# A change to a kernel

A Trainium2 kernel in raw Bass for eight cores. Each change is traced through the code before it is run; then its result is given, and at the end why.

## The inputs

The reference program's inputs, by name, type and shape, before any split over the cores:

~~~text
x: float32 [2, 2048, 512]
ctx_768: float32 [2, 77, 384]
L0_xattn_norm_g: float32 [512]
L0_xattn_norm_b: float32 [512]
L0_xattn_tnorm_g: float32 [384]
L0_xattn_tnorm_b: float32 [384]
L0_xattn_Wq: float32 [512, 512]
L0_xattn_bq: float32 [512]
L0_xattn_Wk: float32 [384, 512]
L0_xattn_bk: float32 [512]
L0_xattn_Wv: float32 [384, 512]
L0_xattn_bv: float32 [512]
L0_ffn_U1: float32 [512, 128]
L0_ffn_V1: float32 [128, 2048]
L0_ffn_b1: float32 [2048]
L0_ffn_U2: float32 [2048, 128]
L0_ffn_V2: float32 [128, 512]
L0_ffn_b2: float32 [512]
~~~

## The kernel

This version passes the check below.

~~~python
from contextlib import ExitStack
import numpy as np
import concourse.bass as bass
from concourse import mybir
ALU = mybir.AluOpType
ACT = mybir.ActivationFunctionType
AX = mybir.AxisListType
F32 = mybir.dt.float32
F32R = mybir.dt.float32r
P = 128
CORES = 8
EPS = 1e-5
HEADS = 16
DMA = 16
VECS = (("ng", 4), ("nb", 4), ("tg", 3), ("tb", 3), ("bq", 4), ("bk", 4), ("b1", 16))
def xattn_ffn(nc, x, ctx, vecs, rows, Wq, Wk, Wv, U1, V1, U2, V2, out):
    TB, D = x.shape
    N, L = ctx.shape
    F = V1.shape[1]
    RANK = V2.shape[0]
    HD = D // HEADS
    DC, LC, FC, TT = D // P, L // P, F // P, TB // P
    J = P // HD
    G = HEADS // J
    TH = TB // 2
    FP = FC // 2
    SCALE = float(HD) ** -0.5
    RING = 3
    HOLD = 3
    assert TB == 512 and D == 512 and RANK == P and J == 4 and DC == G
    with ExitStack() as stack:
        def sb(name, shape, dt=F32):
            return stack.enter_context(nc.sbuf_tensor(name, shape, dt))
        def sem(name):
            return stack.enter_context(nc.semaphore(name))
        xs = sb("xs", [P, TT, D])
        xn = sb("xn", [P, TT, D])
        x1 = sb("x1", [P, TT, D])
        xt = sb("xt", [P, DC, TB])
        wq = sb("wq", [P, G, DC * P])
        xth = sb("xth", [P, DC, TH], F32R)
        xtl = sb("xtl", [P, DC, TH], F32R)
        wqs = sb("wqs", [P, 2, G, DC * P], F32R)
        wk = sb("wk", [P, LC, D])
        wv = sb("wv", [P, LC, D])
        u1 = sb("u1", [P, DC, RANK])
        u1_chunks = sb("u1_chunks", [P, RANK])
        v1 = sb("v1", [P, F])
        u2 = sb("u2", [P, FC, RANK])
        v2 = sb("v2", [P, D])
        qh = sb("qh", [P, G, TB], F32R)
        ql = sb("ql", [P, G, TB], F32R)
        kf = sb("kf", [P, G, N])
        kbd = sb("kbd", [P, G, J * N], F32R)
        kh = sb("kh", [P, G, N], F32R)
        kl = sb("kl", [P, G, N], F32R)
        c_raw = sb("c_raw", [N, L])
        c_nrm = sb("c_nrm", [N, L])
        c_t = sb("c_t", [P, LC, N])
        vs = sb("vs", [N, D])
        ones = sb("ones", [N, G, HD])
        w = sb("w", [N, 2, HEADS, TH])
        yt = sb("yt", [P, 2, G, TH])
        mid = sb("mid", [P, 2, TB], F32R)
        mid2 = sb("mid2", [P, 2, TB], F32R)
        v2s = sb("v2s", [P, 2, D], F32R)
        v1s = sb("v1s", [P, 2, F], F32R)
        row_v = sb("row_v", [N, D])
        row_o = sb("row_o", [P, D])
        vec = sb("vec", [P, sum(n for _, n in VECS)])
        ident = sb("ident", [P, P])
        select_raw = sb("select_raw", [P, G])
        mhalf = sb("mhalf", [P, 2])
        inv_d = sb("inv_d", [P, 1])
        bks = sb("bks", [P, G])
        table = sb("table", [P, 1])
        mneg = sb("mneg", [P, TT, P])
        mneg_t = sb("mneg_t", [P, TB], F32R)
        select = sb("select", [P, G, N], F32R)
        rinv = sb("rinv", [P, TT, HEADS])
        cst = sb("cst", [N, 6]); cmv = sb("cmv", [N, 2]); cvar = sb("cvar", [N, 1]); crs = sb("crs", [N, 1])
        st1 = sb("st1", [P, TT, 6]); mv1 = sb("mv1", [P, TT, 2]); var1 = sb("var1", [P, TT]); rs1 = sb("rs1", [P, TT])
        st2 = sb("st2", [P, TT, 6]); mv2 = sb("mv2", [P, TT, 2]); var2 = sb("var2", [P, TT]); rs2 = sb("rs2", [P, TT])
        y = xn
        u2s = wqs[:].rearrange("p s g (f r) -> p s (g f) r", r=RANK)
        hs = (qh, ql)
        x1b = xn
        x1t = xt
        sums = wk[:, 0, :].rearrange("p (a t) -> p a t", a=2)
        p_sb, mid_f = wk[:, 1, :], wk[:, 2, :]
        h = wv[:, 0:2, :]
        xo = xs
        col, at = {}, 0
        for name, n in VECS:
            col[name] = vec[:, at:at + n]
            at += n
        quad = stack.enter_context(nc.psum_tensor("quad", [P, J, 512], F32))
        high = [stack.enter_context(nc.psum_tensor(f"bank{i}", [P, 512], F32))[:] for i in range(J, 8)]
        bank = [quad[:, i, :] for i in range(J)] + high
        ctx_bank, key_bank, val_bank, mean_bank = bank[5], bank[4], bank[6], bank[5]
        turn_bank = [bank[0:2], bank[4:6]]
        q_bank = [[bank[6], bank[7], bank[6], bank[7]], [bank[7], bank[6], bank[7], bank[6]]]
        max_bank = [bank[0:4], [bank[4], bank[5], bank[4], bank[5]]]
        turned_max = [bank[0], bank[7]]
        y_bank = [[bank[4], bank[5]], [bank[5], bank[0]]]
        sum_bank = [bank[6], bank[6]]
        yb_bank = [[bank[7], bank[4]], [bank[3], bank[0]]]
        back_bank = [[bank[1], bank[2]], [bank[5], bank[3]]]
        p_bank = [bank[7], bank[0]]
        rsb_bank = [bank[1], bank[5]]
        h_bank = [bank[4], bank[7], bank[1]]
        u2_bank = [bank[2], bank[6]]
        out_bank = [bank[3], bank[0], bank[5], bank[2]]
        ctx_in = sem("ctx_in"); vec_in = sem("vec_in"); rowv_in = sem("rowv_in"); rowo_in = sem("rowo_in")
        x_in = [sem(f"x_in{t}") for t in range(TT)]
        wq_in = [sem(f"wq_in{g}") for g in range(G)]
        wk_in = [sem(f"wk_in{c}") for c in range(LC)]
        wv_in = sem("wv_in"); u1_in = sem("u1_in"); v1_in = sem("v1_in"); u2_in = sem("u2_in"); v2_in = sem("v2_in")
        out_done = sem("out_done")
        consts = sem("consts"); ident_done = sem("ident_done"); zeroed = sem("zeroed"); ones_done = sem("ones_done")
        select_sum = sem("select_sum"); select_done = sem("select_done")
        ctx_step = sem("ctx_step"); ctx_rstd = sem("ctx_rstd"); ctx_norm = sem("ctx_norm")
        ct_full = sem("ct_full"); ct_done = sem("ct_done")
        st1_done = sem("st1_done"); mv1_done = sem("mv1_done"); ln1_var = sem("ln1_var"); ln1_rstd = sem("ln1_rstd")
        norm_done = sem("norm_done"); xt_full = sem("xt_full"); xt_act = sem("xt_act"); xt_dve = sem("xt_dve")
        xth_done = sem("xth_done"); xtl_done = sem("xtl_done"); wq_hi = sem("wq_hi"); wq_lo = sem("wq_lo")
        k_full = sem("k_full"); bks_done = sem("bks_done"); kf_done = sem("kf_done")
        kh_done = sem("kh_done"); kbd_dve = sem("kbd_dve"); kbd_act = sem("kbd_act"); kl_done = sem("kl_done")
        v_full = sem("v_full"); v_done = sem("v_done")
        u1_sum = sem("u1_sum"); mean_full = sem("mean_full"); u1_done = sem("u1_done")
        q_full = sem("q_full"); q_hi = sem("q_hi"); q_lo = sem("q_lo")
        max_full = sem("max_full"); max_done = sem("max_done"); mt_full = sem("mt_full"); mt_done = sem("mt_done")
        sc_full = sem("sc_full"); exp_done = sem("exp_done")
        y_full = sem("y_full"); sum_full = sem("sum_full"); yt_done = sem("yt_done"); sums_done = sem("sums_done")
        sb_full = sem("sb_full"); yb_full = sem("yb_full"); rinv_done = sem("rinv_done"); div_done = sem("div_done")
        x1_done = sem("x1_done"); st2_done = sem("st2_done"); mv2_done = sem("mv2_done")
        ln2_var = sem("ln2_var"); ln2_rstd = sem("ln2_rstd"); rsb_full = sem("rsb_full")
        back_full = sem("back_full"); x1t_done = sem("x1t_done")
        p_full = sem("p_full"); p_copy = sem("p_copy"); mid_f_done = sem("mid_f_done"); mid_hi = sem("mid_hi")
        mid_done = sem("mid_done")
        v1_hi = sem("v1_hi"); v1_lo = sem("v1_lo"); u2_hi = sem("u2_hi"); u2_lo = sem("u2_lo")
        h_full = sem("h_full"); gelu_done = sem("gelu_done"); h_hi_act = sem("h_hi_act"); h_hi_dve = sem("h_hi_dve")
        h_lo = sem("h_lo"); h_used = sem("h_used")
        mid2_hi = sem("mid2_hi"); mid2_done = sem("mid2_done"); v2_hi = sem("v2_hi"); v2_lo = sem("v2_lo"); x1b_done = sem("x1b_done"); out_full = sem("out_full"); out_sum = sem("out_sum")
        def half_cols(half):
            return slice(TH * half, TH * (half + 1))
        def tile_cols(t):
            return slice(P * t, P * (t + 1))
        block = stack.enter_context(nc.Block())
        @block.sync
        def _(sp):
            sp.dma_start(c_raw[:], ctx).then_inc(ctx_in, DMA)
            for t in range(2):
                sp.dma_start(xs[:, t, :], x[P * t:P * (t + 1), :]).then_inc(x_in[t], DMA)
            sp.dma_start(vec[:], vecs).then_inc(vec_in, DMA)
            for c in range(LC):
                sp.dma_start(wk[:, c, :], Wk[:, c, :]).then_inc(wk_in[c], DMA)
            for g in range(G):
                sp.dma_start(wq[:, g, :], Wq[g]).then_inc(wq_in[g], DMA)
            for t in range(2, TT):
                sp.dma_start(xs[:, t, :], x[P * t:P * (t + 1), :]).then_inc(x_in[t], DMA)
            sp.dma_start(wv[:], Wv).then_inc(wv_in, DMA)
            sp.dma_start(row_v[:], rows[:, 0:D].to_broadcast([N, D])).then_inc(rowv_in, DMA)
            sp.dma_start(u1[:], U1).then_inc(u1_in, DMA)
            sp.dma_start(v1[:], V1).then_inc(v1_in, DMA)
            sp.dma_start(u2[:], U2).then_inc(u2_in, DMA)
            sp.dma_start(v2[:], V2).then_inc(v2_in, DMA)
            sp.dma_start(row_o[:], rows[:, D:2 * D].to_broadcast([P, D])).then_inc(rowo_in, DMA)
            for t in range(TT):
                sp.wait_ge(out_sum, t + 1)
                sp.dma_start(out[P * t:P * (t + 1), :], xo[:, t, :]).then_inc(out_done, DMA)
            sp.wait_ge(out_done, DMA * TT)
        @block.tensor
        def _(pe):
            def warm_up(n):
                pe.wait_ge(ident_done, 1)
                for _ in range(n):
                    pe.matmul(bank[7][:, 0:P], ident[:], ident[:], start=True, stop=True)
            def turn_context():
                pe.wait_ge(ctx_norm, 1)
                for c in range(LC):
                    mm = pe.transpose(ctx_bank[:, N * c:N * (c + 1)], c_nrm[:, P * c:P * (c + 1)], ident[0:N, 0:N])
                mm.then_inc(ct_full, 1)
            def turn(t):
                half, i = divmod(t, 2)
                pe.wait_ge(norm_done, t + 1)
                if t == 2:
                    pe.wait_ge(ct_done, LC)
                    pe.wait_ge(kf_done, 1)
                for c in range(DC):
                    o = turn_bank[half][c // 2]
                    at = TH * (c % 2) + P * i
                    mm = pe.transpose(o[:, at:at + P], xn[:, t, P * c:P * (c + 1)], ident[:])
                    if c % 2 == 1:
                        mm.then_inc(xt_full, 1)
            def keys(c):
                pe.wait_ge(wk_in[c], DMA)
                pe.wait_ge(ct_done, c + 1)
                for g in range(G):
                    mm = pe.matmul(key_bank[:, N * g:N * (g + 1)], wk[:, c, P * g:P * (g + 1)], c_t[:, c, :],
                                   start=(c == 0 and g == 0), stop=(c == LC - 1 and g == G - 1))
                if c == LC - 1:
                    mm.then_inc(k_full, 1)
            def values(c):
                if c == 0:
                    pe.wait_ge(wv_in, DMA)
                    pe.wait_ge(q_lo, G - 1)
                mm = pe.matmul(val_bank[0:N, :], c_t[:, c, :], wv[:, c, :], start=(c == 0), stop=(c == LC - 1))
                if c == LC - 1:
                    mm.then_inc(v_full, 1)
            def mean_u1():
                pe.wait_ge(u1_sum, 1)
                pe.wait_ge(xth_done, DC)
                pe.wait_ge(xt_dve, 4)
                pe.matmul(mean_bank[:, 0:RANK], inv_d[:].to_broadcast([P, P]), u1_chunks[:], start=True,
                          stop=True).then_inc(mean_full, 1)
            def project_q(half, g):
                o = q_bank[half][g]
                n = G * half + g
                if half == 0:
                    pe.wait_ge(wq_in[g], DMA)
                if half == 1 and g == 1:
                    pe.wait_ge(v_done, 1)
                if n >= 2:
                    pe.wait_ge(q_lo, G if n == G else n - 1)
                if half == 0:
                    for i, c in enumerate((0, 2, 1, 3)):
                        if g == 0:
                            pe.wait_ge(xt_dve if c >= 2 else xt_act, i // 2 + 1)
                        mm = pe.matmul(o[:, 0:TH], wq[:, g, P * c:P * (c + 1)], xt[:, c, 0:TH],
                                       start=(i == 0), stop=(i == DC - 1))
                else:
                    pe.wait_ge(wq_hi, g + 1)
                    for c in range(DC):
                        if g == 0:
                            pe.wait_ge(xth_done, c + 1)
                        pe.matmul(o[:, 0:TH], wqs[:, 0, g, P * c:P * (c + 1)], xth[:, c, :], start=(c == 0), stop=False)
                    pe.wait_ge(wq_lo, g + 1)
                    for c in range(DC):
                        pe.matmul(o[:, 0:TH], wqs[:, 1, g, P * c:P * (c + 1)], xth[:, c, :], start=False, stop=False)
                    if g == 0:
                        pe.wait_ge(xtl_done, 1)
                    for c in range(DC):
                        mm = pe.matmul(o[:, 0:TH], wqs[:, 0, g, P * c:P * (c + 1)], xtl[:, c, :], start=False,
                                       stop=(c == DC - 1))
                mm.then_inc(q_full, 1)
            def max_pass(half, g, k):
                t, s = 2 * half + k, 2 * g + k
                pe.wait_ge(q_hi, G * half + g + 1)
                if half == 0 and s == 0:
                    pe.wait_ge(kbd_dve, 2)
                    pe.wait_ge(kbd_act, 2)
                if half == 1 and s == 0:
                    pe.wait_ge(u1_done, 1)
                deep = 4 if half == 0 else 2
                if s >= deep:
                    pe.wait_ge(max_done, 2 * G * half + s + 1 - deep)
                pe.matmul(max_bank[half][s % 4][:, 0:J * N], qh[:, g, tile_cols(t)], kbd[:, g, :],
                          start=True, stop=True).then_inc(max_full, 1)
            def turn_max(half):
                pe.wait_ge(max_done, 2 * G * (half + 1))
                if half == 1:
                    pe.wait_ge(q_lo, 2 * G)
                for k in range(2):
                    mm = pe.transpose(turned_max[half][:, P * k:P * (k + 1)], mneg[:, 2 * half + k, :], ident[:])
                mm.then_inc(mt_full, 1)
            def scores(half, pair):
                if half or pair:
                    pe.wait_ge(exp_done, G * half + 2 * pair)
                if pair == 0:
                    pe.wait_ge(mt_done, half + 1)
                    pe.wait_ge(q_lo, G * half + G)
                if half == 0 and pair == 0:
                    pe.wait_ge(select_done, 1)
                    pe.wait_ge(kl_done, 1)
                tokens = half_cols(half)
                for i in range(2):
                    g = 2 * pair + i
                    at = slice(TH * i, TH * (i + 1))
                    for j in range(J):
                        r = slice(HD * j, HD * (j + 1))
                        pe.matmul(quad[0:N, j, at], kbd[r, g, N * j:N * (j + 1)], qh[r, g, tokens], start=True, stop=False)
                    for j in range(J):
                        r = slice(HD * j, HD * (j + 1))
                        pe.matmul(quad[0:N, j, at], kl[r, g, :], qh[r, g, tokens], start=False, stop=False)
                    for j in range(J):
                        r = slice(HD * j, HD * (j + 1))
                        pe.matmul(quad[0:N, j, at], kbd[r, g, N * j:N * (j + 1)], ql[r, g, tokens], start=False, stop=False)
                    for j in range(J):
                        r = slice(HD * j, HD * (j + 1))
                        mm = pe.matmul(quad[0:N, j, at], select[r, g, :], mneg_t[r, tokens], start=False, stop=True)
                mm.then_inc(sc_full, 1)
            def weights_values(half, g):
                pe.wait_ge(exp_done, G * half + (g + 1 if half == 0 or g < 2 else G))
                if half == 0 and g == 0:
                    pe.wait_ge(v_done, 1)
                    pe.wait_ge(ones_done, G)
                    pe.wait_ge(max_done, 4 * G)
                    pe.wait_ge(q_lo, 2 * G)
                if half == 1 and g == 0:
                    pe.wait_ge(rinv_done, 2)
                at = slice(TH * (g % 2), TH * (g % 2 + 1))
                for j in range(J):
                    hd = J * g + j
                    mm = pe.matmul(y_bank[half][g // 2][HD * j:HD * (j + 1), at], vs[:, HD * hd:HD * (hd + 1)],
                                   w[:, half, hd, :], start=True, stop=True)
                if g % 2:
                    mm.then_inc(y_full, 1)
                for j in range(J):
                    hd = J * g + j
                    mm = pe.matmul(sum_bank[half][HD * j:HD * (j + 1), 0:TH], ones[:, g, :], w[:, half, hd, :],
                                   start=(g == 0), stop=(g == G - 1))
                if g == G - 1:
                    mm.then_inc(sum_full, 1)
            def turn_y(half):
                pe.wait_ge(sums_done, half + 1)
                for k in range(2):
                    mm = pe.transpose(sum_bank[half][:, P * k:P * (k + 1)], sums[:, half, P * k:P * (k + 1)], ident[:])
                mm.then_inc(sb_full, 1)
                pe.wait_ge(yt_done, 2 * half + 2)
                if half == 0:
                    pe.wait_ge(mt_done, 2)
                for k in range(2):
                    for g in range(G):
                        mm = pe.transpose(yb_bank[half][k][:, P * g:P * (g + 1)], yt[:, half, g, P * k:P * (k + 1)],
                                          ident[:])
                    mm.then_inc(yb_full, 1)
            def turn_back(t):
                half, k = divmod(t, 2)
                if half == 0:
                    pe.wait_ge(exp_done, 2 * G)
                pe.wait_ge(x1_done, t + 1)
                for c in range(DC):
                    mm = pe.transpose(back_bank[half][k][:, P * c:P * (c + 1)], x1[:, t, P * c:P * (c + 1)], ident[:])
                mm.then_inc(back_full, 1)
            def down1(half):
                pe.wait_ge(x1t_done, 2 * half + 2)
                if half == 0:
                    pe.wait_ge(u1_done, 1)
                for c in range(DC):
                    mm = pe.matmul(p_bank[half][:, 0:TH], u1[:, c, :], x1t[:, c, half_cols(half)],
                                   start=(c == 0), stop=(c == DC - 1))
                mm.then_inc(p_full, 1)
            def spread_rstd(half):
                pe.wait_ge(ln2_rstd, half + 1)
                for k in range(2):
                    t = 2 * half + k
                    mm = pe.matmul(rsb_bank[half][:, P * k:P * (k + 1)], rs2[:, t:t + 1].to_broadcast([P, P]), ident[:],
                                   start=True, stop=True)
                mm.then_inc(rsb_full, 1)
            def hidden(half, pair):
                n = FP * half + pair
                if pair == 0:
                    pe.wait_ge(mid_hi, half + 1)
                if n == 0:
                    pe.wait_ge(v1_lo, 4)
                if n >= RING:
                    pe.wait_ge(gelu_done, 2 * (n + 1 - RING))
                for i in range(2):
                    cols = slice(P * (2 * pair + i), P * (2 * pair + i + 1))
                    o = h_bank[n % RING][:, TH * i:TH * (i + 1)]
                    pe.matmul(o, v1s[:, 0, cols], mid[:, 0, half_cols(half)], start=True, stop=False)
                    pe.matmul(o, v1s[:, 1, cols], mid[:, 0, half_cols(half)], start=False, stop=False)
                    if pair == 0:
                        pe.wait_ge(mid_done, half + 1)
                    mm = pe.matmul(o, v1s[:, 0, cols], mid[:, 1, half_cols(half)], start=False, stop=True)
                mm.then_inc(h_full, 1)
            def down2_hi(half, pair):
                n = FP * half + pair
                if half == 0:
                    pe.wait_ge(h_hi_act, pair + 1)
                else:
                    pe.wait_ge(h_hi_dve, pair + 1)
                if n == 0:
                    pe.wait_ge(u2_lo, 4)
                o = u2_bank[half][:, 0:TH]
                for i in range(2):
                    f = 2 * pair + i
                    for part in range(2):
                        pe.matmul(o, u2s[:, part, f, :], hs[0][:, n % HOLD, TH * i:TH * (i + 1)],
                                  start=(f == 0 and part == 0), stop=False)
            def down2_lo(half, pair):
                n = FP * half + pair
                o = u2_bank[half][:, 0:TH]
                pe.wait_ge(h_lo, n + 1)
                for i in range(2):
                    f = 2 * pair + i
                    mm = pe.matmul(o, u2s[:, 0, f, :], hs[1][:, n % HOLD, TH * i:TH * (i + 1)],
                                   start=False, stop=(f == FC - 1))
                mm.then_inc(h_used, 1)
            def up2(t):
                pe.wait_ge(mid2_hi, t + 1)
                if t == 0:
                    pe.wait_ge(v2_lo, 1)
                    pe.wait_ge(mid_done, 2)
                pe.matmul(out_bank[t][:], mid2[:, 0, tile_cols(t)], v2s[:, 0, :], start=True, stop=False)
                pe.matmul(out_bank[t][:], mid2[:, 0, tile_cols(t)], v2s[:, 1, :], start=False, stop=False)
                pe.wait_ge(mid2_done, t + 1)
                pe.matmul(out_bank[t][:], mid2[:, 1, tile_cols(t)], v2s[:, 0, :], start=False, stop=True).then_inc(out_full, 1)
            warm_up(10)
            warm_up(1)
            turn_context()
            warm_up(1)
            warm_up(1)
            warm_up(1)
            warm_up(1)
            warm_up(1)
            keys(0)
            warm_up(1)
            keys(1)
            turn(0)
            turn(1)
            keys(2)
            project_q(0, 0)
            warm_up(1)
            project_q(0, 1)
            max_pass(0, 0, 0)
            project_q(0, 2)
            max_pass(0, 0, 1)
            turn(2)
            max_pass(0, 1, 0)
            max_pass(0, 1, 1)
            max_pass(0, 2, 0)
            turn(3)
            values(0)
            project_q(0, 3)
            max_pass(0, 2, 1)
            values(1)
            values(2)
            max_pass(0, 3, 0)
            mean_u1()
            max_pass(0, 3, 1)
            project_q(1, 0)
            project_q(1, 1)
            max_pass(1, 0, 0)
            turn_max(0)
            max_pass(1, 0, 1)
            project_q(1, 2)
            max_pass(1, 1, 0)
            scores(0, 0)
            max_pass(1, 1, 1)
            max_pass(1, 2, 0)
            project_q(1, 3)
            max_pass(1, 2, 1)
            max_pass(1, 3, 0)
            max_pass(1, 3, 1)
            scores(0, 1)
            turn_max(1)
            weights_values(0, 0)
            weights_values(0, 1)
            scores(1, 0)
            weights_values(0, 2)
            weights_values(0, 3)
            scores(1, 1)
            turn_y(0)
            weights_values(1, 0)
            weights_values(1, 1)
            turn_back(0)
            turn_back(1)
            weights_values(1, 2)
            weights_values(1, 3)
            down1(0)
            spread_rstd(0)
            turn_y(1)
            hidden(0, 0)
            hidden(0, 1)
            hidden(0, 2)
            turn_back(2)
            hidden(0, 3)
            turn_back(3)
            hidden(0, 4)
            down2_hi(0, 0)
            down2_lo(0, 0)
            down2_hi(0, 1)
            hidden(0, 5)
            down2_lo(0, 1)
            down2_hi(0, 2)
            down2_lo(0, 2)
            down2_hi(0, 3)
            hidden(0, 6)
            down2_lo(0, 3)
            hidden(0, 7)
            down1(1)
            spread_rstd(1)
            down2_hi(0, 4)
            down2_lo(0, 4)
            down2_hi(0, 5)
            down2_lo(0, 5)
            down2_hi(0, 6)
            hidden(1, 0)
            hidden(1, 1)
            down2_lo(0, 6)
            hidden(1, 2)
            down2_hi(0, 7)
            hidden(1, 3)
            hidden(1, 4)
            down2_hi(1, 0)
            down2_lo(0, 7)
            down2_lo(1, 0)
            hidden(1, 5)
            down2_hi(1, 1)
            down2_lo(1, 1)
            hidden(1, 6)
            down2_hi(1, 2)
            down2_lo(1, 2)
            down2_hi(1, 3)
            down2_lo(1, 3)
            hidden(1, 7)
            up2(0)
            down2_hi(1, 4)
            down2_lo(1, 4)
            down2_hi(1, 5)
            down2_lo(1, 5)
            down2_hi(1, 6)
            down2_lo(1, 6)
            down2_hi(1, 7)
            down2_lo(1, 7)
            up2(1)
            up2(2)
            up2(3)
        @block.scalar
        def _(act):
            def exp_table():
                act.wait_ge(consts, 1)
                act.activation(table[:], mhalf[:, 0:1], ACT.Exp)
            def gelu_table():
                act.activation(table[:], mhalf[:, 0:1], ACT.Gelu_apprx_tanh)
            def context():
                act.wait_ge(vec_in, DMA)
                act.wait_ge(ct_full, 1)
                for c in range(LC):
                    act.activation(c_t[:, c, :], ctx_bank[:, N * c:N * (c + 1)], ACT.Identity, bias=col["tb"][:, c:c + 1],
                                   scale=col["tg"][:, c:c + 1]).then_inc(ct_done, 1)
            def key_block(j):
                act.wait_ge(kh_done, 1)
                act.wait_ge(zeroed, 1)
                act.activation(kbd[HD * j:HD * (j + 1), :, N * j:N * (j + 1)], kh[HD * j:HD * (j + 1), :, :],
                               ACT.Copy).then_inc(kbd_act, 1)
            def turned():
                act.wait_ge(xt_full, 3)
                for c in range(2):
                    act.activation(xt[:, c, half_cols(0)], turn_bank[0][0][:, TH * c:TH * (c + 1)], ACT.Identity,
                                   bias=col["nb"][:, c:c + 1], scale=col["ng"][:, c:c + 1]).then_inc(xt_act, 1)
            def turned_hi(c):
                if c < 2:
                    act.wait_ge(xt_full, 7)
                else:
                    act.wait_ge(xt_dve, 4)
                act.activation(xth[:, c, :], turn_bank[1][c // 2][:, TH * (c % 2):TH * (c % 2 + 1)], ACT.Identity,
                               bias=col["nb"][:, c:c + 1], scale=col["ng"][:, c:c + 1]).then_inc(xth_done, 1)
            def query_weight_hi(g):
                act.wait_ge(wq_in[g], DMA)
                act.activation(wqs[:, 0, g, :], wq[:, g, :], ACT.Copy).then_inc(wq_hi, 1)
            def query(half, g):
                act.wait_ge(q_full, G * half + g + 1)
                act.activation(qh[:, g, half_cols(half)], q_bank[half][g][:, 0:TH], ACT.Identity,
                               bias=col["bq"][:, g:g + 1]).then_inc(q_hi, 1)
            def exponent(half, g):
                act.wait_ge(sc_full, 2 * half + g // 2 + 1)
                act.activation(w[:, half, J * g:J * (g + 1), :], quad[0:N, :, TH * (g % 2):TH * (g % 2 + 1)],
                               ACT.Exp).then_inc(exp_done, 1)
            def lift(half, i):
                act.wait_ge(y_full, 2 * half + i + 1)
                act.activation(yt[:, half, 2 * i:2 * i + 2, :], y_bank[half][i][:].rearrange("p (g t) -> p g t", g=2),
                               ACT.Copy).then_inc(yt_done, 1)
            def turned_back(t):
                half, k = divmod(t, 2)
                act.wait_ge(back_full, t + 1)
                act.activation(x1t[:, :, tile_cols(t)], back_bank[half][k][:].rearrange("p (c t) -> p c t", c=DC),
                               ACT.Copy).then_inc(x1t_done, 1)
            def copy_p(half):
                act.wait_ge(p_full, half + 1)
                act.activation(p_sb[:, half_cols(half)], p_bank[half][:, 0:TH], ACT.Copy).then_inc(p_copy, 1)
            def weight_hi(part):
                cols = slice(D * part, D * (part + 1))
                act.wait_ge(v1_in, DMA)
                act.activation(v1s[:, 0, cols], v1[:, cols], ACT.Copy).then_inc(v1_hi, 1)
            def weight3_hi():
                act.wait_ge(v2_in, DMA)
                act.activation(v2s[:, 0, :], v2[:], ACT.Copy).then_inc(v2_hi, 1)
            def weight2_hi(part):
                four = slice(4 * part, 4 * (part + 1))
                act.wait_ge(u2_in, DMA)
                act.wait_ge(q_full, G + part + 1)
                act.activation(u2s[:, 0, four, :], u2[:, four, :], ACT.Copy).then_inc(u2_hi, 1)
            def gelu(half, pair):
                n = FP * half + pair
                act.wait_ge(h_full, n + 1)
                if n >= 2:
                    act.wait_ge(h_lo, n - 1)
                for i in range(2):
                    f = 2 * pair + i
                    act.activation(h[:, n % 2, TH * i:TH * (i + 1)], h_bank[n % RING][:, TH * i:TH * (i + 1)],
                                   ACT.Gelu_apprx_tanh, bias=col["b1"][:, f:f + 1]).then_inc(gelu_done, 1)
            def round_h(pair):
                act.wait_ge(gelu_done, 2 * pair + 2)
                if pair >= HOLD:
                    act.wait_ge(h_used, pair + 1 - HOLD)
                act.activation(hs[0][:, pair % HOLD, :], h[:, pair % 2, :], ACT.Copy).then_inc(h_hi_act, 1)
            exp_table()
            context()
            query_weight_hi(0)
            turned()
            key_block(2)
            query(0, 0)
            key_block(3)
            query_weight_hi(1)
            query_weight_hi(2)
            query_weight_hi(3)
            query(0, 1)
            query(0, 2)
            turned_hi(0)
            turned_hi(1)
            turned_hi(2)
            turned_hi(3)
            query(0, 3)
            query(1, 0)
            query(1, 1)
            weight2_hi(0)
            weight2_hi(1)
            query(1, 2)
            weight_hi(0)
            exponent(0, 0)
            exponent(0, 1)
            query(1, 3)
            weight2_hi(2)
            weight_hi(1)
            exponent(0, 2)
            exponent(0, 3)
            lift(0, 0)
            weight3_hi()
            weight_hi(2)
            exponent(1, 0)
            exponent(1, 1)
            weight2_hi(3)
            lift(0, 1)
            exponent(1, 2)
            exponent(1, 3)
            lift(1, 0)
            weight_hi(3)
            turned_back(0)
            turned_back(1)
            lift(1, 1)
            copy_p(0)
            gelu_table()
            gelu(0, 0)
            round_h(0)
            gelu(0, 1)
            turned_back(2)
            round_h(1)
            gelu(0, 2)
            round_h(2)
            gelu(0, 3)
            round_h(3)
            gelu(0, 4)
            round_h(4)
            turned_back(3)
            gelu(0, 5)
            gelu(0, 6)
            round_h(5)
            copy_p(1)
            round_h(6)
            gelu(0, 7)
            round_h(7)
            gelu(1, 0)
            gelu(1, 1)
            gelu(1, 2)
            gelu(1, 3)
            gelu(1, 4)
            gelu(1, 5)
            gelu(1, 6)
            gelu(1, 7)
        @block.vector
        def _(dve):
            def select_sums():
                dve.wait_ge(ident_done, 1)
                dve.tensor_reduce(select_raw[:], ident[:].rearrange("p (j i) -> p i j", j=J)[:, 0:G, :], AX.X,
                                  ALU.add).then_inc(select_sum, 1)
            def context_stats():
                dve.wait_ge(ctx_in, DMA)
                dve.bn_stats(cst[:], c_raw[:]).then_inc(ctx_step, 1)
            def context_variance():
                dve.wait_ge(ctx_step, 1)
                dve.bn_aggr(cmv[:], cst[:]).then_inc(ctx_step, 1)
            def context_eps():
                dve.wait_ge(ctx_step, 2)
                dve.tensor_scalar(cvar[:], cmv[:, 1:2], EPS, None, ALU.add).then_inc(ctx_step, 1)
            def context_normalise():
                dve.wait_ge(ctx_rstd, 1)
                dve.tensor_scalar(c_nrm[:], c_raw[:], cmv[:, 0:1], crs[:], ALU.subtract, ALU.mult).then_inc(ctx_norm, 1)
            def key_bias():
                dve.wait_ge(vec_in, DMA)
                dve.tensor_scalar(bks[:], col["bk"], SCALE, None, ALU.mult).then_inc(bks_done, 1)
            def keys_out():
                dve.wait_ge(k_full, 1)
                dve.wait_ge(bks_done, 1)
                dve.scalar_tensor_tensor(out=kf[:], in0=key_bank[:, 0:G * N].rearrange("p (g n) -> p g n", g=G), scalar=SCALE,
                                         in1=bks[:].unsqueeze(2).to_broadcast([P, G, N]), op0=ALU.mult,
                                         op1=ALU.add).then_inc(kf_done, 1)
            def keys_hi():
                dve.wait_ge(kf_done, 1)
                dve.tensor_copy(kh[:], kf[:]).then_inc(kh_done, 1)
            def key_block(j):
                dve.wait_ge(kh_done, 1)
                dve.wait_ge(zeroed, 1)
                dve.tensor_copy(kbd[HD * j:HD * (j + 1), :, N * j:N * (j + 1)],
                                kh[HD * j:HD * (j + 1), :, :]).then_inc(kbd_dve, 1)
            def u1_sums():
                dve.wait_ge(u1_in, DMA)
                dve.tensor_reduce(u1_chunks[:], u1[:].rearrange("p c n -> p n c"), AX.X, ALU.add).then_inc(u1_sum, 1)
            def u1_centred():
                dve.wait_ge(mean_full, 1)
                dve.tensor_tensor(u1[:], u1[:], mean_bank[:, 0:RANK].unsqueeze(1).to_broadcast([P, DC, RANK]),
                                  ALU.subtract).then_inc(u1_done, 1)
            def values_out():
                dve.wait_ge(v_full, 1)
                dve.wait_ge(rowv_in, DMA)
                dve.tensor_tensor(vs[:], val_bank[0:N, :], row_v[:], ALU.add).then_inc(v_done, 1)
            def stats1(t):
                dve.wait_ge(x_in[t], DMA)
                dve.bn_stats(st1[:, t, :], xs[:, t, :]).then_inc(st1_done, 1)
            def aggregate1(t):
                dve.wait_ge(st1_done, t + 1)
                dve.bn_aggr(mv1[:, t, :], st1[:, t, :]).then_inc(mv1_done, 1)
            def variance1(t):
                dve.wait_ge(mv1_done, t + 1)
                dve.tensor_scalar(var1[:, t:t + 1], mv1[:, t, 1:2], 1.0 + EPS, EPS * EPS, ALU.mult, ALU.add).then_inc(ln1_var, 1)
            def normalise(t):
                dve.wait_ge(ln1_rstd, t + 1)
                dve.tensor_scalar(xn[:, t, :], xs[:, t, :], mv1[:, t, 0:1], rs1[:, t:t + 1], ALU.subtract,
                                  ALU.mult).then_inc(norm_done, 1)
            def turned(half):
                dve.wait_ge(xt_full, 4 * half + 4)
                for c in range(2, DC):
                    dve.tensor_scalar(xt[:, c, half_cols(half)], turn_bank[half][1][:, TH * (c - 2):TH * (c - 1)],
                                      col["ng"][:, c:c + 1], col["nb"][:, c:c + 1], ALU.mult, ALU.add).then_inc(xt_dve, 1)
            def turned_low(c):
                dve.wait_ge(xth_done, 2)
                dve.tensor_scalar(xt[:, c, TH:TB], turn_bank[1][0][:, TH * c:TH * (c + 1)],
                                  col["ng"][:, c:c + 1], col["nb"][:, c:c + 1], ALU.mult, ALU.add).then_inc(xt_dve, 1)
            def tokens_lo():
                dve.wait_ge(xth_done, DC)
                dve.wait_ge(xt_dve, 6)
                dve.tensor_tensor(xtl[:], xt[:, :, TH:TB], xth[:], ALU.subtract).then_inc(xtl_done, 1)
            def query_lo(half, g):
                n = G * half + g
                dve.wait_ge(q_hi, n + 1)
                dve.scalar_tensor_tensor(out=ql[:, g, half_cols(half)], in0=q_bank[half][g][:, 0:TH],
                                         scalar=col["bq"][:, g:g + 1], in1=qh[:, g, half_cols(half)], op0=ALU.add,
                                         op1=ALU.subtract).then_inc(q_lo, 1)
            def reduce_max(half, g, k):
                t, s = 2 * half + k, 2 * g + k
                if s == 0 and half == 0:
                    dve.wait_ge(zeroed, 2)
                dve.wait_ge(max_full, 2 * G * half + s + 1)
                dve.tensor_reduce(mneg[:, t, g:g + HD * (J - 1) + 1:HD],
                                  max_bank[half][s % 4][:, 0:J * N].rearrange("p (j n) -> p j n", j=J), AX.X, ALU.max,
                                  negate=True).then_inc(max_done, 1)
            def turned_max_copy(half):
                dve.wait_ge(mt_full, half + 1)
                dve.tensor_copy(mneg_t[:, half_cols(half)], turned_max[half][:, 0:TH]).then_inc(mt_done, 1)
            def sums_copy(half):
                dve.wait_ge(sum_full, half + 1)
                dve.tensor_copy(sums[:, half, :], sum_bank[half][:, 0:TH]).then_inc(sums_done, 1)
            def invert(half):
                dve.wait_ge(sb_full, half + 1)
                for k in range(2):
                    dve.reciprocal(rinv[:, 2 * half + k, :].rearrange("p (g j) -> p g j", j=J),
                                   sum_bank[half][:, P * k:P * (k + 1)].rearrange("p (j i) -> p i j", j=J)[:, 0:G, :]).then_inc(rinv_done, 1)
            def divide(t):
                half, k = divmod(t, 2)
                dve.wait_ge(rinv_done, t + 1)
                dve.wait_ge(yb_full, t + 1)
                dve.tensor_tensor(y[:, t, :].rearrange("p (h d) -> p h d", d=HD),
                                  yb_bank[half][k][:].rearrange("p (h d) -> p h d", d=HD),
                                  rinv[:, t, :].unsqueeze(2).to_broadcast([P, HEADS, HD]), ALU.mult).then_inc(div_done, 1)
            def residual(t):
                dve.wait_ge(div_done, t + 1)
                dve.tensor_tensor(x1[:, t, :], xs[:, t, :], y[:, t, :], ALU.add).then_inc(x1_done, 1)
            def stats2(t):
                dve.wait_ge(x1_done, t + 1)
                dve.bn_stats(st2[:, t, :], x1[:, t, :]).then_inc(st2_done, 1)
            def aggregate2(t):
                dve.wait_ge(st2_done, t + 1)
                dve.bn_aggr(mv2[:, t, :], st2[:, t, :]).then_inc(mv2_done, 1)
            def variance2(half):
                two = slice(2 * half, 2 * half + 2)
                dve.wait_ge(mv2_done, 2 * half + 2)
                dve.tensor_scalar(var2[:, two], mv2[:, two, 1], EPS, None, ALU.add).then_inc(ln2_var, 1)
            def middle(half):
                cols = half_cols(half)
                dve.wait_ge(p_copy, half + 1)
                dve.wait_ge(rsb_full, half + 1)
                dve.tensor_tensor(mid_f[:, cols], rsb_bank[half][:, 0:TH], p_sb[:, cols], ALU.mult).then_inc(mid_f_done, 1)
            def middle_hi(half):
                cols = half_cols(half)
                dve.wait_ge(mid_f_done, half + 1)
                dve.tensor_copy(mid[:, 0, cols], mid_f[:, cols]).then_inc(mid_hi, 1)
            def middle_lo(half):
                cols = half_cols(half)
                dve.wait_ge(mid_hi, half + 1)
                dve.tensor_tensor(mid[:, 1, cols], mid_f[:, cols], mid[:, 0, cols], ALU.subtract).then_inc(mid_done, 1)
            def split_hi(pair):
                n = FP + pair
                dve.wait_ge(gelu_done, 2 * n + 2)
                dve.wait_ge(h_used, n + 1 - HOLD)
                dve.tensor_copy(hs[0][:, n % HOLD, :], h[:, n % 2, :]).then_inc(h_hi_dve, 1)
            def split(half, pair):
                n = FP * half + pair
                dve.wait_ge(h_hi_dve if half else h_hi_act, pair + 1)
                dve.tensor_tensor(hs[1][:, n % HOLD, :], h[:, n % 2, :], hs[0][:, n % HOLD, :],
                                  ALU.subtract).then_inc(h_lo, 1)
            def middle2(t):
                half = t // 2
                dve.wait_ge(h_used, FP * (half + 1))
                at = P * (t % 2)
                dve.tensor_copy(mid2[:, 0, tile_cols(t)], u2_bank[half][:, at:at + P]).then_inc(mid2_hi, 1)
            def middle2_lo(t):
                at = P * (t % 2)
                dve.wait_ge(mid2_hi, t + 1)
                dve.tensor_tensor(mid2[:, 1, tile_cols(t)], u2_bank[t // 2][:, at:at + P], mid2[:, 0, tile_cols(t)],
                                  ALU.subtract).then_inc(mid2_done, 1)
            def result(t):
                dve.wait_ge(x1b_done, t + 1)
                dve.wait_ge(out_full, t + 1)
                dve.tensor_tensor(xo[:, t, :], out_bank[t][:], x1b[:, t, :], ALU.add).then_inc(out_sum, 1)
            context_stats()
            context_variance()
            context_eps()
            stats1(0)
            context_normalise()
            aggregate1(0)
            stats1(1)
            variance1(0)
            key_bias()
            normalise(0)
            aggregate1(1)
            variance1(1)
            normalise(1)
            turned(0)
            keys_out()
            keys_hi()
            key_block(0)
            stats1(2)
            key_block(1)
            aggregate1(2)
            query_lo(0, 0)
            variance1(2)
            stats1(3)
            aggregate1(3)
            normalise(2)
            variance1(3)
            select_sums()
            query_lo(0, 1)
            reduce_max(0, 0, 0)
            normalise(3)
            query_lo(0, 2)
            reduce_max(0, 0, 1)
            reduce_max(0, 1, 0)
            turned(1)
            u1_sums()
            turned_low(0)
            turned_low(1)
            reduce_max(0, 1, 1)
            reduce_max(0, 2, 0)
            query_lo(0, 3)
            tokens_lo()
            values_out()
            reduce_max(0, 2, 1)
            u1_centred()
            reduce_max(0, 3, 0)
            reduce_max(0, 3, 1)
            query_lo(1, 0)
            reduce_max(1, 0, 0)
            turned_max_copy(0)
            reduce_max(1, 0, 1)
            query_lo(1, 1)
            reduce_max(1, 1, 0)
            query_lo(1, 2)
            reduce_max(1, 1, 1)
            reduce_max(1, 2, 0)
            reduce_max(1, 2, 1)
            query_lo(1, 3)
            reduce_max(1, 3, 0)
            reduce_max(1, 3, 1)
            turned_max_copy(1)
            sums_copy(0)
            invert(0)
            divide(0)
            divide(1)
            residual(0)
            residual(1)
            stats2(0)
            stats2(1)
            aggregate2(0)
            sums_copy(1)
            aggregate2(1)
            variance2(0)
            middle(0)
            middle_hi(0)
            invert(1)
            middle_lo(0)
            divide(2)
            residual(2)
            divide(3)
            residual(3)
            split(0, 0)
            stats2(2)
            aggregate2(2)
            split(0, 1)
            stats2(3)
            aggregate2(3)
            variance2(1)
            split(0, 2)
            split(0, 3)
            split(0, 4)
            split(0, 5)
            middle(1)
            middle_hi(1)
            middle_lo(1)
            split(0, 6)
            split(0, 7)
            split_hi(0)
            split(1, 0)
            split_hi(1)
            split(1, 1)
            middle2(0)
            split_hi(2)
            middle2(1)
            split(1, 2)
            split_hi(3)
            split(1, 3)
            split_hi(4)
            split(1, 4)
            middle2_lo(0)
            split_hi(5)
            split(1, 5)
            split_hi(6)
            split(1, 6)
            split_hi(7)
            middle2_lo(1)
            split(1, 7)
            result(0)
            middle2(2)
            middle2(3)
            middle2_lo(2)
            middle2_lo(3)
            result(1)
            result(2)
            result(3)
        @block.gpsimd
        def _(pool):
            def constants():
                pool.memset(mhalf[:], -0.5).then_inc(consts, 1)
                pool.memset(ident[:], 0.0).then_inc(consts, 1)
                pool.memset(inv_d[:], 1.0 / D)
            def identity():
                pool.wait_ge(consts, 2)
                pool.affine_select(out=ident[:], in_=ident[:], compare_op=ALU.not_equal, fill=1.0, base=0,
                                   pattern=[[-1, P]], channel_multiplier=1).then_inc(ident_done, 1)
            def clear_keys():
                pool.memset(kbd[:].bitcast(F32), 0.0).then_inc(zeroed, 1)
            def clear_maxima():
                pool.memset(mneg[:], 0.0).then_inc(zeroed, 1)
            def context_rstd():
                pool.wait_ge(ctx_step, 3)
                pool.tensor_tensor(crs[:], cvar[:], mhalf[0:N, 0:1], ALU.pow).then_inc(ctx_rstd, 1)
            def rstd1(t):
                pool.wait_ge(ln1_var, t + 1)
                pool.tensor_tensor(rs1[:, t:t + 1], var1[:, t:t + 1], mhalf[:, 0:1], ALU.pow).then_inc(ln1_rstd, 1)
            def rstd2(half):
                two = slice(2 * half, 2 * half + 2)
                pool.wait_ge(ln2_var, half + 1)
                pool.tensor_tensor(rs2[:, two], var2[:, two], mhalf[:], ALU.pow).then_inc(ln2_rstd, 1)
            def ones_columns():
                pool.memset(ones[:], 0.0).then_inc(zeroed, 1)
                pool.wait_ge(zeroed, 3)
                for g in range(G):
                    pool.memset(ones[:, g, g:g + 1], 1.0).then_inc(ones_done, 1)
            def selector():
                pool.wait_ge(select_sum, 1)
                pool.tensor_copy(select[:], select_raw[:].unsqueeze(2).to_broadcast([P, G, N])).then_inc(select_done, 1)
            def keys_lo():
                pool.wait_ge(kh_done, 1)
                pool.tensor_tensor(kl[:], kf[:], kh[:], ALU.subtract).then_inc(kl_done, 1)
            def query_weight_lo(g):
                pool.wait_ge(wq_hi, g + 1)
                pool.tensor_tensor(wqs[:, 1, g, :], wq[:, g, :], wqs[:, 0, g, :], ALU.subtract).then_inc(wq_lo, 1)
            def weight_lo(part):
                cols = slice(D * part, D * (part + 1))
                pool.wait_ge(v1_hi, part + 1)
                pool.tensor_tensor(v1s[:, 1, cols], v1[:, cols], v1s[:, 0, cols], ALU.subtract).then_inc(v1_lo, 1)
            def weight3_lo():
                pool.wait_ge(v2_hi, 1)
                pool.tensor_tensor(v2s[:, 1, :], v2[:], v2s[:, 0, :], ALU.subtract).then_inc(v2_lo, 1)
            def weight2_lo(part):
                four = slice(4 * part, 4 * (part + 1))
                pool.wait_ge(u2_hi, part + 1)
                pool.tensor_tensor(u2s[:, 1, four, :], u2[:, four, :], u2s[:, 0, four, :], ALU.subtract).then_inc(u2_lo, 1)
            def bias2(t):
                if t == 0:
                    pool.wait_ge(rowo_in, DMA)
                pool.wait_ge(x1_done, t + 1)
                pool.tensor_tensor(x1b[:, t, :], x1[:, t, :], row_o[:], ALU.add).then_inc(x1b_done, 1)
            constants()
            identity()
            context_rstd()
            rstd1(0)
            clear_keys()
            rstd1(1)
            query_weight_lo(0)
            rstd1(2)
            clear_maxima()
            rstd1(3)
            ones_columns()
            query_weight_lo(1)
            keys_lo()
            query_weight_lo(2)
            selector()
            weight2_lo(0)
            query_weight_lo(3)
            weight_lo(0)
            weight2_lo(1)
            weight3_lo()
            weight2_lo(2)
            weight_lo(1)
            weight_lo(2)
            bias2(0)
            weight2_lo(3)
            weight_lo(3)
            rstd2(0)
            bias2(1)
            rstd2(1)
            bias2(2)
            bias2(3)
def build():
    nc = bass.Bass("TRN2", target_bir_lowering=False, num_devices=CORES)
    shapes = [("x", (512, 512)), ("ctx", (77, 384)), ("vecs", (P, sum(n for _, n in VECS))), ("rows", (1, 1024)),
              ("Wq", (4, P, 512)), ("Wk", (P, 3, 512)), ("Wv", (P, 3, 512)), ("U1", (P, 4, 128)), ("V1", (P, 2048)),
              ("U2", (P, 16, 128)), ("V2", (P, 512))]
    args = [nc.dram_tensor(f"in_{n}", s, F32, kind="ExternalInput").ap() for n, s in shapes]
    args.append(nc.dram_tensor("out", (512, 512), F32, kind="ExternalOutput").ap())
    xattn_ffn(nc, *args)
    return nc
def kernel(**inputs):
    from concourse.bass_utils import run_bass_kernel_spmd
    a = {n: np.asarray(v) for n, v in inputs.items()}
    att, ffn = "L0_xattn_", "L0_ffn_"
    x, ctx = a["x"], a["ctx_768"]
    B, T, D = x.shape
    per_batch = CORES // B
    TB = T // per_batch
    def chunked(w):
        return w.reshape(-1, P, w.shape[1]).transpose(1, 0, 2)
    vec_of = {"ng": att + "norm_g", "nb": att + "norm_b", "tg": att + "tnorm_g", "tb": att + "tnorm_b",
              "bq": att + "bq", "bk": att + "bk", "b1": ffn + "b1"}
    wq = chunked(a[att + "Wq"]).reshape(P, -1, D // P, P).transpose(2, 0, 1, 3).reshape(D // P, P, D)
    shared = {
        "vecs": np.concatenate([a[vec_of[n]].reshape(-1, P).T for n, _ in VECS], axis=1),
        "rows": np.concatenate([a[att + "bv"], a[ffn + "b2"]]).reshape(1, -1),
        "Wq": wq, "Wk": chunked(a[att + "Wk"]), "Wv": chunked(a[att + "Wv"]), "U1": chunked(a[ffn + "U1"]),
        "V1": a[ffn + "V1"], "U2": chunked(a[ffn + "U2"]), "V2": a[ffn + "V2"],
    }
    shared = {f"in_{n}": np.ascontiguousarray(v) for n, v in shared.items()}
    maps = []
    for c in range(CORES):
        b, i = divmod(c, per_batch)
        maps.append({"in_x": np.ascontiguousarray(x[b, TB * i:TB * (i + 1)]), "in_ctx": np.ascontiguousarray(ctx[b]), **shared})
    r = run_bass_kernel_spmd(build(), maps, core_ids=list(range(CORES)))
    return np.stack([r.results[c]["out"] for c in range(CORES)]).reshape(B, T, D)
~~~

## The check

Each version is built for the chip and then run in the instruction-level simulator with its race detector on. The run must end, and the outputs must be finite and agree with the reference within bounds. A version can fail by a data race, a semaphore race, a deadlock, NaN or inf, wrong values, a read of memory that it has not written, or a refusal by the build. The simulator fills memory that was never written with NaN and refuses most reads of bytes that still belong to an earlier tile.

## Change 1, to the kernel above

~~~diff
--- before.py
+++ after.py
@@ -97,10 +97,10 @@
         quad = stack.enter_context(nc.psum_tensor("quad", [P, J, 512], F32))
         high = [stack.enter_context(nc.psum_tensor(f"bank{i}", [P, 512], F32))[:] for i in range(J, 8)]
         bank = [quad[:, i, :] for i in range(J)] + high
-        ctx_bank, key_bank, val_bank, mean_bank = bank[5], bank[4], bank[6], bank[5]
+        ctx_bank, key_bank, val_bank, mean_bank = bank[5], bank[4], bank[7], bank[5]
         turn_bank = [bank[0:2], bank[4:6]]
-        q_bank = [[bank[6], bank[7], bank[6], bank[7]], [bank[7], bank[6], bank[7], bank[6]]]
-        max_bank = [bank[0:4], [bank[4], bank[5], bank[4], bank[5]]]
+        q_bank = [[bank[7], bank[6], bank[7], bank[6]], [bank[6], bank[7], bank[6], bank[7]]]
+        max_bank = [2 * bank[0:4], 3 * bank[4:6] + 2 * [bank[5]]]
         turned_max = [bank[0], bank[7]]
         y_bank = [[bank[4], bank[5]], [bank[5], bank[0]]]
         sum_bank = [bank[6], bank[6]]
@@ -252,10 +252,10 @@
                     pe.wait_ge(kbd_act, 2)
                 if half == 1 and s == 0:
                     pe.wait_ge(u1_done, 1)
-                deep = 4 if half == 0 else 2
+                deep = 4 if half == 0 else 2 if s < 6 else 1
                 if s >= deep:
                     pe.wait_ge(max_done, 2 * G * half + s + 1 - deep)
-                pe.matmul(max_bank[half][s % 4][:, 0:J * N], qh[:, g, tile_cols(t)], kbd[:, g, :],
+                pe.matmul(max_bank[half][s][:, 0:J * N], qh[:, g, tile_cols(t)], kbd[:, g, :],
                           start=True, stop=True).then_inc(max_full, 1)
             def turn_max(half):
                 pe.wait_ge(max_done, 2 * G * (half + 1))
@@ -295,8 +295,10 @@
                 if half == 0 and g == 0:
                     pe.wait_ge(v_done, 1)
                     pe.wait_ge(ones_done, G)
+                    pe.wait_ge(max_done, 2 * G + 5)
+                    pe.wait_ge(q_lo, 2 * G - 1)
+                if half == 0 and g == 2:
                     pe.wait_ge(max_done, 4 * G)
-                    pe.wait_ge(q_lo, 2 * G)
                 if half == 1 and g == 0:
                     pe.wait_ge(rinv_done, 2)
                 at = slice(TH * (g % 2), TH * (g % 2 + 1))
@@ -754,7 +756,7 @@
                     dve.wait_ge(zeroed, 2)
                 dve.wait_ge(max_full, 2 * G * half + s + 1)
                 dve.tensor_reduce(mneg[:, t, g:g + HD * (J - 1) + 1:HD],
-                                  max_bank[half][s % 4][:, 0:J * N].rearrange("p (j n) -> p j n", j=J), AX.X, ALU.max,
+                                  max_bank[half][s][:, 0:J * N].rearrange("p (j n) -> p j n", j=J), AX.X, ALU.max,
                                   negate=True).then_inc(max_done, 1)
             def turned_max_copy(half):
                 dve.wait_ge(mt_full, half + 1)
~~~

### Trace

1. The diff, hunk by hunk.
 - Bank table: `val_bank` moves from bank 6 to bank 7.
 - `q_bank` swaps banks 6 and 7: half 0 becomes 7,6,7,6 and half 1 becomes 6,7,6,7.
 - `max_bank` becomes two lists of eight: half 0 is 0,1,2,3,0,1,2,3 and half 1 is 4,5,4,5,4,5,5,5.
 - `max_pass`: `deep` is 4 in half 0; in half 1 it is 2 for s < 6 and 1 for s = 6, 7. The index is `s`.
 - `weights_values(0, 0)`: waits `max_done` 13 and `q_lo` 7. `weights_values(0, 2)` gains `max_done` 16.
 - `reduce_max`: index `s` in place of `s % 4`.

2. List construction. `bank` is a Python list, so `2 * bank[0:4]` has 8 entries. `3 * bank[4:6] + 2 * [bank[5]]` has 6 + 2 = 8 entries. The largest s is 2*3+1 = 7, so the index is in range. Writer and reader use the same expression, so they name the same bank.

3. Reuse in half 1 of the maxima. s=2 on bank 4 waits `max_done` 8+2+1-2 = 9, meaning s=0 has been reduced. s=5 on bank 5 waits 12, meaning s=3 has been reduced. s=6 on bank 5 follows s=5 there and waits 8+7-1 = 14, meaning s=5 has been reduced. s=7 on bank 5 waits 15, meaning s=6 has been reduced. Every reuse is covered.

4. Does the deeper wait close a cycle? s=7 needs `reduce_max(1, 3, 0)`, which follows `query_lo(1, 3)` on the Vector queue. That needs `query(1, 3)` on the Scalar queue, which follows `exponent(0, 1)`. The exponent needs `scores(0, 0)`, and the query needs `project_q(1, 3)`; both are issued on TensorE before `max_pass(1, 3, 1)`. For s=6, the reduction of s=5 comes before `query_lo(1, 3)`. No cycle.

5. `weights_values(0, 0)` writes bank 4 (`y_bank[0][0]`) and bank 6 (`sum_bank`). The last maxima user of bank 4 is s=4, count 8+5 = 13, which matches `2 * G + 5`. The last query user of bank 6 is (1,2), n=6, so `q_lo` 7 matches `2 * G - 1`. Bank 5 is first written at g=2, behind `max_done` 16. In addition, `turn_max(1)` stands earlier on TensorE and already waits `max_done` 16 and `q_lo` 8. These relaxed waits are sound.

6. Values on bank 7. `values(0)` waits `q_lo, G - 1` = 3, so the reads of n=2, now on bank 7, are finished. `project_q(0, 3)` is issued between `values(0)` and `values(1)`, but targets bank 6, so its start flag leaves the open group on bank 7 alone. `project_q(1, 1)` takes bank 7 and waits `v_done` 1. That order closes.

7. Query reuse on each bank.
 - n=2 (bank 7, after n=0) waits `q_lo` 1.
 - n=3 (bank 6, after n=1) waits 2.
 - n=4 (bank 6, after n=3) waits 4.
 - n=5 (bank 7) waits 4 and `v_done`.
 - n=6 (bank 6, after n=4) waits 5.
 - n=7 (bank 7, after n=5) waits 6.
 - `turn_max(1)` on bank 7 waits `q_lo` 8.
 All of these close among the queries themselves.

8. Who else names bank 7? `warm_up` does: `pe.matmul(bank[7][:, 0:P], ident[:], ident[:], start=True, stop=True)`, and its only wait is `pe.wait_ge(ident_done, 1)`. Most calls come before the first query. One does not, because the TensorE order reads `project_q(0, 0)`, `warm_up(1)`, `project_q(0, 1)`.

9. Does that call meet live data? `q_bank[0][0]` is now bank 7, and `project_q(0, 0)` writes columns 0 to 255 of it, then increments `q_full` to 1. The warm-up follows at once and writes columns 0 to 127 of the same bank. `query(0, 0)` on ScalarE waits `q_full` 1 and reads `q_bank[half][g][:, 0:TH]`, columns 0 to 255. `query_lo(0, 0)` on VectorE waits `q_hi` 1 and reads the same columns. Before the change the first query sat on bank 6, and bank 7 was free until `project_q(0, 1)`.

10. Could some wait order the warm-up against those reads? `ident_done` was reached long before. The first TensorE wait on `q_lo` is in `project_q(0, 2)`, after the warm-up. `q_full` comes from the last matmul of `project_q(0, 0)`, ahead of the warm-up, so ScalarE's wait does not include the warm-up either. The warm-up itself increments nothing. Hence its write is unordered with the ScalarE read and the VectorE read of the same bytes. The Trainium skill's PSUM page adds that TensorE writing a bank while ScalarE or VectorE reads that bank and quadrant is a collision that the hardware does not arbitrate.

11. What would the values be? TensorE matmuls complete in program order, so the warm-up lands after the projection. Its product is the identity, in columns 0 to 127. `qh` for group 0 and token tile 0 could therefore hold identity plus bias instead of queries. Wrong values follow on schedules where the overwrite lands before the read, but the missing order exists on every schedule.

12. The other warm-up calls: the ten, and the single ones before `keys(0)` and between `keys(0)` and `keys(1)`, precede `project_q(0, 0)` on the same queue. They touch bank 7 before anything live is there. Only the call between the first two projections is harmful.

13. Weighing. The maxima banks, the relaxed waits and the values bank all hold. The bank swap puts the first query under an unguarded `warm_up(1)` write on bank 7, against a ScalarE read and a VectorE read that nothing orders. The race detector should report this before the outputs are compared; corrupted queries are the secondary effect. The forecast is a data race on bank 7.

Verdict before the run: it fails with a data race (chance of passing: 3 in 100).

### Result

The version failed with a data race.

~~~text
PsumBankConflict: PSUM bank conflict (core 0): Activation READ(bank7) and the earlier PE WRITE(bank7) both use PSUM bank 7, partitions 0-31, and nothing orders them: the earlier instruction is PE instruction #45 and engine Activation is only synchronized with PE instructions through #44.
Prior Instruction I-144 :  PE Matmult out=[dt.float32@bank7_set:[[512, 128], [1, 128]]] in=[dt.float32@ident_set:[[128, 128], [1, 128]], dt.float32@ident_set:[[128, 128], [1, 128]]] start_tensor_calc=True stop_tensor_calc=True tile_size=(128, 128) tile_position=(0, 0) 
Current Instruction I-865 : ACT Activation out=[dt.float32r@qh_set:[[2048, 128], [1, 256]]] in=[dt.float32@bank7_set:[[512, 128], [1, 256]], dt.float32@vec_set+14:[[38, 128], [1, 1]], 1, 0] func=ActivationFunctionType.Identity  update:S[q_hi]++1
~~~

## Trying a fix

Step 9 found it: I-144 (PE instruction #45) is the `warm_up(1)` after `project_q(0, 0)`; I-865 is `query(0, 0)`, whose `q_full` wait orders PE only through #44. The swap needs its counterpart in `warm_up`: bank 6, idle until `project_q(0, 1)`.

~~~diff
--- before.py
+++ after.py
@@ -176,5 +176,5 @@
                 pe.wait_ge(ident_done, 1)
                 for _ in range(n):
-                    pe.matmul(bank[7][:, 0:P], ident[:], ident[:], start=True, stop=True)
+                    pe.matmul(bank[6][:, 0:P], ident[:], ident[:], start=True, stop=True)
             def turn_context():
                 pe.wait_ge(ctx_norm, 1)
~~~

Every warm-up now writes bank 6 before `project_q(0, 1)`, the first live writer there, on the same TensorE queue. Its start flag overwrites the warm-up product, and its readers wait `q_full` 2, after all warm-ups. Bank 7 is left to the first query. No wait or count changes. A second fault hidden in the relaxed waits or maxima banks is the remaining risk, but their recounted orders close, so a pass is likely. Chance of passing: 95 in 100.

The patched version passed the check.

The run confirms that the race on bank 7 is gone and that no second fault shows in the simulator; the patched version was not run on a chip. The patch cures the fault, adds no order and gives up no part of the change. The shallower waits in `weights_values` are not proven alone, since `turn_max(1)` already waits for 16 and 8.

## Why change 1 failed

The deciding rule comes from the message and the Trainium skill's PSUM page: two engines on one bank and quadrant need an order. Before the change the first query lay on bank 6, and bank 7 held only warm-up output, which nothing reads, until `project_q(0, 1)`, later on the same queue. A chip would be exposed too, to a collision or to identity values in columns 0 to 127 (not run).

The trace in hindsight. Steps 8 to 10 decided it, and they hold. The VectorE read named in step 10 is equally unordered in the code but is not in the message. The patched version keeps the maxima banks, the shallower waits and the values bank of steps 3 to 7, and its pass agrees with those steps for the simulator. It does not test the shallower waits of step 5 by themselves, because `turn_max(1)` stands before them on TensorE. The identity values of step 11 are not run.

To carry over. When a change reassigns PSUM banks, list every writer of each bank, including dummy matmuls that name the bank directly and signal nothing, and check that each write not covered by a result's semaphore increment, and not ordered before it, is ordered after that result's readers.
